# A change to a kernel

A Trainium2 kernel in raw Bass. Each change is traced through the code before it is run; then its result is given, and at the end why.

## The inputs

The reference program's inputs, by name, type and shape:

~~~text
x: float32 [16, 256, 2048]
ctx_4096: float32 [16, 256, 2048]
L0_attn_bv_q: float32 [4, 512]
L0_attn_bv_k: float32 [4, 512]
L0_attn_bv_v: float32 [4, 512]
L0_xattn_Wq: float32 [512, 256]
L0_xattn_Wk: float32 [512, 256]
L0_xattn_Wv: float32 [512, 256]
L0_xattn_Wo: float32 [256, 512]
L0_xattn_bo: float32 [256]
L0_xattn_g: float32 [1, 256, 1]
L0_ffn_router_w: float32 [4, 2048]
L0_ffn_A: float32 [4, 16, 2048]
L0_ffn_B: float32 [4, 2048, 16]
~~~

## The kernel

This version passes the check below. Parts that the changes do not touch are left out, as marked.

~~~python
from contextlib import ExitStack
import numpy as np
import concourse.bass as bass
from concourse import mybir
F32 = mybir.dt.float32
F32R = mybir.dt.float32r
ACT = mybir.ActivationFunctionType
ALU = mybir.AluOpType
AX = mybir.AxisListType
P = 128
B, T, D = 16, 256, 2048
H, HD = 4, 512
CT_, NT_, DT_ = T // P, D // P, HD // P
HID, LH, LD = 512, 8, 64
# ... lines 15 to 17 left out
AH = 4
ARW = ER + E
CH = 4
LN_EPS = 1e-5
LORA_SCALE = 16.0 / 16.0 ** 0.5
HI, LO = 0, 1
def bank_of(stage, n, m=0):
    return {"qk": 4, "x2t": 6 + n % 2, "mid": 5, "k": m, "midt": 3, "av": 6 + m,
            "et": m % 2 if n < 2 or (n == 2 and m < 2) else 6 + m % 2, "g": 5, "gated": 2, "mt": 4, "delta": 6 + n % 2, "q": n % 3, "qt": 3 + n % 2, "y": 5 + 2 * (n % 2), "yt": 6}[stage]
# ... lines 27 to 70 left out
def build(nc, x, xt, ctx, ctxt, bv_q, bv_k, bv_v, bq_col, bk_col, wqt, wkt, wvt, wot, bo, g, art, bt, out):
    with ExitStack() as stack:
        def sb(name, shape, dt=F32):
            return stack.enter_context(nc.sbuf_tensor(name, shape, dt))
        def sem(name):
            return stack.enter_context(nc.semaphore(name))
        wq = sb("wq", [P, CT_, 2, HID], F32R)
# ... lines 78 to 86 left out
        ident = sb("ident", [P, P])
        halfmask = sb("halfmask", [P, 3, P])
        pairmask = sb("pairmask", [P, P])
        before = sb("before", [P, E, E])
# ... lines 91 to 94 left out
        xa = sb("xa", [P, CT_, D])
        x2 = sb("x2", [P, CT_, D])
# ... lines 97 to 102 left out
        c_part = sb("c_part", [P, 2, CT_, D], F32R)
        ct_part = sb("ct_part", [P, NT_, 2, T], F32R)
        e_buf = sb("e_buf", [P, D])
        t_part = sb("t_part", [P, 2, 2, 512], F32R)
        m_part = sb("m_part", [P, OT_, 2, T], F32R)
        xv = sb("xv", [P, CT_, HD])
        ybuf = sb("ybuf", [P, 4, T])
# ... lines 110 to 117 left out
        kmax4 = sb("kmax4", [P, CH])
        knmax = sb("knmax", [P, 1])
        kden4 = sb("kden4", [P, CH])
        kden = sb("kden", [P, 1])
        krden = sb("krden", [P, 1])
        qmin = sb("qmin", [P, 2, LH])
        qden = sb("qden", [P, 2, LH])
        qrden = sb("qrden", [P, 2, LH])
        yss = sb("yss", [P, 2, 2])
        ln_gate = sb("ln_gate", [P, 1])
        yssm = sb("yssm", [P, 2])
        yr = sb("yr", [P, 2, 2])
        stats = sb("stats", [P, 3, CT_, CH, 6])
        mv = sb("mv", [P, 3, CT_, 2])
        ve = sb("ve", [P, 3, CT_])
        rstd = sb("rstd", [P, 3, CT_])
        nmr = sb("nmr", [P, 3, CT_])
# ... lines 135 to 142 left out
        def bank(stage, n=0, m=0):
            return ps[bank_of(stage, n, m)]
        bank_full = [sem(f"bank_full{b}") for b in range(8)]
        bank_free = [sem(f"bank_free{b}") for b in range(8)]
        def full(i, stage, n=0, m=0):
            return bank_full[bank_of(stage, n, m)], use_number(i, stage, n, m)
# ... lines 149 to 165 left out
        c_hi, c_lo = sem("c_hi"), sem("c_lo")
        ct_hi, ct_lo = sem("ct_hi"), sem("ct_lo")
        kmax_step, kmax_ready = sem("kmax_step"), sem("kmax_ready")
        kden_step, krden_ready = sem("kden_step"), sem("krden_ready")
        et_hi, g_chunk = sem("et_hi"), sem("g_chunk")
        m_hi, m_lo = sem("m_hi"), sem("m_lo")
        res_added = sem("res_added")
        ln_stats = [sem(f"ln_stats{k}") for k in range(3)]
        ln_var = [sem(f"ln_var{k}") for k in range(3)]
        ln_rstd = [sem(f"ln_rstd{k}") for k in range(3)]
        ln_nmr = [sem(f"ln_nmr{k}") for k in range(3)]
        ln_done = [sem(f"ln_done{k}") for k in range(3)]
        x1_hi, x1_lo, xv_made = sem("x1_hi"), sem("x1_lo"), sem("xv_made")
        q_min, q_sub, q_exp, q_sum, q_rden, q_norm = sem("q_min"), sem("q_sub"), sem("q_exp"), sem("q_sum"), sem("q_rden"), sem("q_norm")
        qt_hi = sem("qt_hi")
        y_made, y_square, y_guard, y_r = sem("y_made"), sem("y_square"), sem("y_guard"), sem("y_r")
        x2t_hi, mid_used = sem("x2t_hi"), sem("mid_used")
# ... lines 183 to 189 stand in the diff
        def raw_slot(kind, k):
            return raw[:, RAW.index((kind, k)) % 2, :]
# ... lines 192 to 195 left out
        def rounds(engine_type, first, heads, linear, rest):
            first()
            heads(0, False)
            with nc.Fori(1, B, engines=(engine_type,), hint_back_edge=True) as i:
                linear(i - 1, i)
                heads(i, True)
            linear(B - 1, None)
            rest(B)
# ... lines 204 to 246 left out
        def _(pe):
            mm = nc.tensor.matmul
            def free(i, stage, n=0, m=0):
                v = use_number(i, stage, n, m) - 1
                if not (isinstance(v, int) and v <= 0):
                    pe.wait_ge(bank_free[bank_of(stage, n, m)], v)
            def three(dst, stat, mov, first, last):
                mm(dst, stat(HI), mov(HI), start=first, stop=False)
                mm(dst, stat(HI), mov(LO), start=False, stop=False)
                return mm(dst, stat(LO), mov(HI), start=False, stop=last)
# ... lines 257 to 275 left out
            def av(i, h):
                pe.wait_ge(prob_ready, i * H + h + 1)
                pe.wait_ge(xn_lo, i * H + h + 1)
                for t in range(CT_):
                    free(i, "av", h, t)
                    for s in range(t + 1):
                        last = three(bank("av", h, t)[:, :], lambda p: prob_part[:, p, s + t, :],
                                     lambda p: xn_part[:, p, s, :], s == 0, s == t)
                    last.then_inc(bank_full[bank_of("av", h, t)], 1)
            def kproj(i, h, between=()):
                for c in range(CH):
                    if h == 0:
                        pe.wait_ge(c_lo, i * CH + c + 1)
                    free(i, "k", h, c)
                    for k in range(CT_):
                        last = three(bank("k", h, c)[:, :], lambda p: wk[:, k, p, h * P:(h + 1) * P],
                                     lambda p: c_part[:, p, k, c * 512:(c + 1) * 512], k == 0, k == CT_ - 1)
                    last.then_inc(bank_full[bank_of("k", h, c)], 1)
# ... lines 294 to 296 left out
            def keys_turned(i, h, c):
                pe.wait_ge(*freed(i, "k", h, c))
                free(i, "et", h, c)
                for n in range(4):
# ... lines 301 to 321 stand in the diff
                free(i, "mt", h, s)
                dst = bank("mt", h, s)
                if s == 0:
                    pe.wait_ge(*freed(i, "g", h))
                    for k in range(CT_):
                        last = nc.tensor.transpose(dst[:, k * P:(k + 1) * P], gs[:, k * P:(k + 1) * P], ident[:])
                elif s == 1:
                    for k in range(CT_):
                        last = mm(dst[:, 0:P], wv[:, k, h * P:(h + 1) * P], gt[:, k, :], start=k == 0,
                                  stop=k == CT_ - 1)
                else:
# ... lines 333 to 339 stand in the diff
                        o = (dt * CT_ + t) * P
                        last = nc.tensor.transpose(bank("x2t", j)[:, o:o + P],
                                                   x2[:, t, (2 * j + dt) * P:(2 * j + dt + 1) * P], ident[:])
                last.then_inc(bank_full[bank_of("x2t", j)], 1)
# ... lines 344 to 349 stand in the diff
                        last = three(bank("mid")[0:ARW, 0:T], lambda p: ar[:, 2 * j + dt, p, :],
# ... lines 351 to 358 stand in the diff
                for t in range(CT_):
                    last = nc.tensor.transpose(bank("midt")[:, t * P:t * P + ARW], midt[0:ARW, t * P:(t + 1) * P],
                                               ident[0:ARW, 0:ARW])
                last.then_inc(bank_full[bank_of("midt", 0)], 1)
            def gated_transpose(i):
                pe.wait_ge(gated_ready, i * 4)
                free(i, "gated")
                for t in range(CT_):
                    last = nc.tensor.transpose(bank("gated")[:, t * P:(t + 1) * P],
                                               gated[:, t, :, :].rearrange("p a e -> p (a e)"), ident[:])
                last.then_inc(bank_full[bank_of("gated", 0)], 1)
            def delta(i, ks):
                for k in ks:
                    if k == 0:
                        pe.wait_ge(*freed(i, "gated"))
                    t, c = divmod(k, CH)
                    free(i, "delta", k)
                    for p in (HI, LO):
# ... lines 377 to 394 stand in the diff
                        free(i, "qt", n)
                        for j in range(OT_):
                            last = nc.tensor.transpose(bank("qt", n)[:, j * P:(j + 1) * P],
# ... lines 398 to 403 stand in the diff
                        if n == 0:
                            pe.wait_ge(m_lo, (i + 1) * OT_)
                        pair, a = divmod(n, 2)
# ... lines 407 to 425 stand in the diff
                    return ([(s, lambda s=s: mt(i, h, s)) for s in range(3)]
                            + ([(c, lambda k=k: delta(i, [k])) for c, k in enumerate(ks)] if ffn else []))
# ... lines 428 to 436 stand in the diff
                qk(i, 1)
                if ffn:
                    mid_transpose(i)
                contexts(i, 0)
                if ffn:
# ... lines 442 to 445 left out
                qk(i, 2)
                contexts(i, 1)
                av(i, 2)
                qk(i, 3)
                kproj(i, 2, with_delta(1, range(4, 8)))
# ... lines 451 to 472 stand in the diff
                x2_turned(i, 1)
                x2_down(i)
                mid_transpose(i)
                gated_transpose(i)
                delta(i, range(8))
# ... lines 478 to 484 stand in the diff
            act.wait_ge(consts_loaded, 16 * 13)
            for v, src in enumerate((e_buf[:, :], xa[:, 1, :], vb[:])):
                for h in range(H):
                    activation(xv[:, 0, :], src[:, h * HD:(h + 1) * HD], ACT.Abs,
                               accum_out=alpha[:, v, h:h + 1]).then_inc(setup_abs, 1)
                    act.wait_ge(setup_abs, v * H + h + 1)
            def xt_split_hi(i, h):
                act.wait_ge(*raw_arrived(i, "xt", h))
                for half in range(2):
                    if not (isinstance(i, int) and i == 0 and h == 0):
                        if half == 0:
                            act.wait_ge(qk_half, i * H + h)
                        elif h > 0:
                            act.wait_ge(*full(i, "qk", h - 1))
                        else:
                            act.wait_ge(bank_full[4], use_before(i, "qk", 3))
# ... lines 501 to 547 left out
            def gt_copy(i, h):
                act.wait_ge(*full(i, "mt", h, 0))
                activation(gt[:].rearrange("p k d -> p (k d)"), bank("mt", h, 0)[:, 0:T],
                           ACT.Copy).then_inc(bank_free[4], 1)
            def m_hi_part(i, h):
                act.wait_ge(*freed(i, "mt", h, 2))
                activation(m_part[:, h, HI, :], msum, ACT.Copy).then_inc(m_hi, 1)
            def xv_split_hi(i, h):
                act.wait_ge(xv_made, i * H + h + 1)
                if h > 0:
                    act.wait_ge(*full(i, "av", h - 1, 1))
                activation(xn_part[:, HI, :, :], xv[:], ACT.Copy).then_inc(xn_hi, 1)
            def mid_copies(i):
                act.wait_ge(*full(i, "mid"))
                activation(midt[0:ARW, :], bank("mid")[0:ARW, 0:T], ACT.Copy).then_inc(bank_free[5], 1)
            def md_copy(i):
                act.wait_ge(*full(i, "midt"))
                activation(md[:], bank("midt")[:, 0:T].rearrange("p (t n) -> p t n", t=CT_)[:, :, 0:ARW],
                           ACT.Copy).then_inc(bank_free[bank_of("midt", 0)], 1)
            def gates_exp(i):
                act.wait_ge(gate_diff, i)
                activation(gexp[:], gdif[:], ACT.Exp).then_inc(gate_exp, 1)
            def gated_hi_part(i):
                act.wait_ge(*full(i, "gated"))
                activation(gated_part[:, HI, :, :].rearrange("p t n -> p (t n)"), bank("gated")[:, 0:T],
                           ACT.Copy).then_inc(gated_hi, 1)
            def x1_split_hi(i, c):
                act.wait_ge(ln_done[0], i * 8 + 2 * c + 2)
# ... lines 576 to 586 stand in the diff
                        if n >= 2 and n % 2 == 0:
                            act.wait_ge(y_made, i * (NT_ // 2) + n // 2)
# ... lines 589 to 613 stand in the diff
                        for a in range(2):
                            last = activation(ybuf[:, (2 * q + a) % 4, :], bank("y", q)[:, a * T:(a + 1) * T],
                                              ACT.Copy, scale=yr[:, q % 2, a:a + 1])
                        last.then_inc(bank_free[bank_of("y", q)], 1)
                    q, a = divmod(s - 5, 2)
                    if a == 0 and 0 <= q < NT_ // 2:
                        act.wait_ge(*full(i, "y", q))
                        if q >= 2:
                            act.wait_ge(*full(i, "yt", q - 2))
                        for a in range(2):
                            activation(ybuf[:, (2 * q + a) % 4, :], bank("y", q)[:, a * T:(a + 1) * T], ACT.Square,
                                       accum_out=yss[:, q % 2, a:a + 1]).then_inc(y_square, 1)
                    if nxt is not None and s in ahead:
# ... lines 627 to 632 stand in the diff
                        x2t_hi_parts(i, 2 * c + 1)
                    exp_keys(i, 0, [c])
# ... lines 635 to 647 stand in the diff
                g_scale(i, 0)
                if ffn:
                    gated_hi_part(i)
# ... lines 651 to 660 stand in the diff
                g_scale(i, 1)
                tanh(i, 3)
                xv_split_hi(i, 3)
                gt_copy(i, 1)
                m_hi_part(i, 1)
# ... lines 666 to 668 left out
                exp_keys(i, 3, [0, 1])
                et_hi_parts(i, 2, 2)
# ... lines 671 to 686 stand in the diff
                for c in range(CH):
# ... lines 688 to 693 stand in the diff
                md_copy(i)
                gates_exp(i)
                gated_hi_part(i)
            rounds(mybir.EngineType.Activation, first, heads, linear, rest)
        @block.gpsimd
        def _(pool):
            tt = nc.gpsimd.tensor_tensor
# ... lines 701 to 739 left out
            def ct_split_lo(i, c):
                pool.wait_ge(ct_hi, i * CH + c + 1)
                tt(ct_part[:, 4 * c:4 * c + 4, LO, :], raw_slot("ct", c).rearrange("p (k n) -> p k n", k=4),
                   ct_part[:, 4 * c:4 * c + 4, HI, :].bitcast(F32), ALU.subtract).then_inc(ct_lo, 1)
                pool.wait_ge(ct_lo, i * CH + c + 1)
                pool.sem_inc(raw_used, 1)
            def xv_make(i, h):
                pool.wait_ge(x_loaded[h], i * 16 + 16)
                if not (isinstance(i, int) and i == 0 and h == 0):
                    pool.wait_ge(xn_lo, i * H + h)
                cols = slice(h * HD, (h + 1) * HD)
                tt(xv[:], xa[:, :, cols], vb[:, cols].unsqueeze(1).to_broadcast([P, CT_, HD]),
                   ALU.mult).then_inc(xv_made, 1)
            def xv_split_lo(i, h):
                pool.wait_ge(xn_hi, i * H + h + 1)
                tt(xn_part[:, LO, :, :], xv[:], xn_part[:, HI, :, :].bitcast(F32),
                   ALU.subtract).then_inc(xn_lo, 1)
            def x1_split_lo(i, c):
                pool.wait_ge(x1_hi, i * CH + c + 1)
                tt(c_part[:, LO, :, c * 512:(c + 1) * 512], xa[:, :, c * 512:(c + 1) * 512],
                   c_part[:, HI, :, c * 512:(c + 1) * 512].bitcast(F32), ALU.subtract).then_inc(x1_lo, 1)
# ... lines 761 to 797 stand in the diff
                ct_split_lo(0, 1)
                c_split_lo(0, 0)
                ct_split_lo(0, 2)
                c_split_lo(0, 1)
                ct_split_lo(0, 3)
                c_split_lo(0, 2)
# ... lines 804 to 810 stand in the diff
            done = [0]
            def link(ins):
# ... lines 813 to 867 left out
            def ct_split_hi(i, c):
                dve.wait_ge(*raw_arrived(i, "ct", c))
                v.tensor_copy(ct_part[:, 4 * c:4 * c + 4, HI, :],
                              raw_slot("ct", c).rearrange("p (k n) -> p k n", k=4)).then_inc(ct_hi, 1)
# ... lines 872 to 882 left out
            def x2t_lo_parts(i, j):
                dve.wait_ge(x2t_hi, (i - 1) * 8 + j + 1)
                v.tensor_tensor(t_part[:, j % 2, LO, :], bank("x2t", j)[:, :],
                                t_part[:, j % 2, HI, :].bitcast(F32),
                                ALU.subtract).then_inc(bank_free[bank_of("x2t", j)], 1)
            def key_min(i, h, c):
                dve.wait_ge(*full(i, "k", h, c))
                v.tensor_reduce(kmax4[:, c:c + 1], bank("k", h, c)[:, :], AX.X, ALU.min).then_inc(kmax_step, 1)
                if c == CH - 1:
                    dve.wait_ge(kmax_step, i * 16 + h * 4 + 4)
                    v.tensor_reduce(knmax[:], kmax4[:], AX.X, ALU.min).then_inc(kmax_ready, 1)
# ... lines 894 to 902 left out
            def et_lo_parts(i, h, c):
                dve.wait_ge(et_hi, i * 16 + h * 4 + c + 1)
                v.tensor_tensor(t_part[:, c % 2, LO, :], bank("et", h, c)[:, :],
                                t_part[:, c % 2, HI, :].bitcast(F32),
                                ALU.subtract).then_inc(bank_free[bank_of("et", h, c)], 1)
            def cx_mask(i, h):
                dve.wait_ge(*full(i, "mt", h, 1))
                v.tensor_tensor(cx[:], bank("mt", h, 1)[:, 0:P], pairmask[:], ALU.mult).then_inc(bank_free[4], 1)
            def m_add(i, h):
                dve.wait_ge(*full(i, "mt", h, 2))
                v.tensor_tensor(msum, bank("mt", h, 2)[:, 0:T], bo8[:], ALU.add).then_inc(bank_free[4], 1)
            def m_lo_part(i, h):
                dve.wait_ge(m_hi, i * OT_ + h + 1)
                v.tensor_tensor(m_part[:, h, LO, :], msum, m_part[:, h, HI, :].bitcast(F32),
                                ALU.subtract).then_inc(m_lo, 1)
# ... lines 918 to 934 left out
            def ln_finish(r, w):
                dve.wait_ge(ln_rstd[w], r + 1)
                v.scalar_tensor_tensor(nmr[:, w, :], mv[:, w, :, 0], -1.0, rstd[:, w, :], ALU.mult,
                                       ALU.mult).then_inc(ln_nmr[w], 1)
                dve.wait_ge(ln_nmr[w], r + 1)
            def ln_apply(buf, w, t, cols):
                v.tensor_scalar(buf[:, t, cols], buf[:, t, cols], rstd[:, w, t:t + 1], nmr[:, w, t:t + 1],
                                ALU.mult, ALU.add).then_inc(ln_done[w], 1)
# ... lines 943 to 968 left out
            def gate_mid(i):
# ... lines 970 to 973 left out
                for t in range(CT_):
                    for a in range(2):
                        v.scalar_tensor_tensor(gated[:, t, a, :].rearrange("p (e r) -> p e r", e=E),
                                               md[:, t, 0:ER].rearrange("p (e r) -> p e r", e=E), LORA_SCALE,
                                               gdif[:, t, :].unsqueeze(2).to_broadcast([P, E, R]),
                                               ALU.mult, ALU.mult).then_inc(gated_ready, 1)
            def gated_lo_part(i):
                dve.wait_ge(gated_hi, i)
                v.tensor_tensor(gated_part[:, LO, :, :].rearrange("p t n -> p (t n)"), bank("gated")[:, 0:T],
                                gated_part[:, HI, :, :].rearrange("p t n -> p (t n)").bitcast(F32),
                                ALU.subtract).then_inc(bank_free[bank_of("gated", 0)], 1)
            def ffn_add(i, k):
                t, c = divmod(k, CH)
                cols = slice(c * 512, (c + 1) * 512)
                dve.wait_ge(*full(i, "delta", k))
                v.tensor_tensor(x2[:, t, cols], x2[:, t, cols], bank("delta", k)[:, :],
                                ALU.add).then_inc(bank_free[bank_of("delta", k)], 1)
            def ffn_stats(i, k):
# ... lines 992 to 1046 stand in the diff
                        dve.wait_ge(qt_hi, i * NT_ + n + 1)
# ... lines 1048 to 1054 stand in the diff
                        v.scalar_tensor_tensor(x2[:, 0, cols], bank("yt", q)[:, 0:T], g16[:, 0:1], xa[:, 0, cols],
                                               ALU.mult, ALU.add)
                        v.scalar_tensor_tensor(x2[:, 1, cols], bank("yt", q)[:, T:2 * T], g16[:, 1:2],
                                               xa[:, 1, cols], ALU.mult,
                                               ALU.add).then_inc(bank_free[bank_of("yt", q)], 1)
                    if a == 0 and 0 <= q < NT_ // 2 and q % 2 == 1:
                        c = q // 2
                        dve.wait_ge(*freed(i, "yt", q))
                        for t in range(CT_):
                            v.bn_stats(stats[:, 1, t, c, :], x2[:, t, c * 512:(c + 1) * 512]).then_inc(
                                ln_stats[1], 1)
                    if nxt is not None and s in ahead:
# ... lines 1067 to 1088 stand in the diff
                et_lo_parts(i, 0, 2)
                if ffn:
                    gate_mid(i)
                et_lo_parts(i, 0, 3)
                xt_split_d(i, 2)
                if ffn:
# ... lines 1095 to 1118 left out
                for c in range(CH):
# ... lines 1120 to 1122 left out
                    if c == 2:
                        m_add(i, 1)
                    if ffn:
                        ffn_add(i, 4 + c)
                        if c < 3:
                            ffn_stats(i, 4 + c)
# ... lines 1129 to 1157 stand in the diff
                for c in range(CH):
                    ct_split_hi(0, c)
                    if c == 0:
                        xt_split_d(0, 0)
            def rest(i):
                ln_finish(i - 1, 1)
# ... lines 1164 to 1170 left out
                for k in range(8):
                    ffn_add(i, k)
                    if k > 0:
# ... lines 1174 to 1180 stand in the diff
           L0_xattn_Wo, L0_xattn_bo, L0_xattn_g, L0_ffn_router_w, L0_ffn_A, L0_ffn_B):
    import concourse.bacc as bacc
# ... lines 1183 to 1211 left out
~~~

## The check

Each version is built for the chip and then run in the instruction-level simulator with its race detector on. The run must end, and the outputs must be finite and agree with the reference within bounds. A version can fail by a data race, a semaphore race, a deadlock, NaN or inf, wrong values, a read of memory that it has not written, or a refusal by the build. The simulator fills memory that was never written with NaN and refuses most reads of bytes that still belong to an earlier tile. The race detector takes semaphore waits and drains, with what follows from them, as order. Queue order serves between TensorE's matmuls and transposes, except in the row-tile case below; on another engine it does not order a compute instruction's write after an earlier compute instruction's read, whatever the distance. It also counts as data races, when nothing orders them, two engines on one PSUM bank and 32-partition quadrant, reads included; two matmuls from different row tiles of one tiling mode into one bank and quadrant; and two Pool instructions in which different Q7 cores both read or both write the same 16 partitions, the cores being counted from each operand's start partition. A wait on an engine's compute instruction covers its earlier compute instructions. Most reads of SBUF or PSUM bytes last written under another tensor's name are refused, padding included.

## Change 1, to the kernel above

~~~diff
--- before.py
+++ after.py
@@ -183,7 +183,7 @@
         gate_step, gate_diff, gate_exp, gated_ready = sem("gate_step"), sem("gate_diff"), sem("gate_exp"), sem("gated_ready")
         gated_hi, gate_norm = sem("gated_hi"), sem("gate_norm")
         gate_order = sem("gate_order")
-        delta_added = sem("delta_added")
+        x2_normed, x3_begun = sem("x2_normed"), sem("x3_begun")
         RAW = [("ct", 0), ("xt", 0), ("ct", 1), ("c", 0), ("ct", 2), ("c", 1), ("ct", 3), ("c", 2), ("c", 3),
                ("xt", 1), ("xt", 2), ("xt", 3)]
         NRAW = len(RAW)
@@ -301,21 +301,21 @@
                     last = nc.tensor.transpose(bank("et", h, c)[:, n * P:(n + 1) * P],
                                                e_buf[:, (4 * c + n) * P:(4 * c + n + 1) * P], ident[:])
                 last.then_inc(bank_full[bank_of("et", h, c)], 1)
-            def context(i, h, c):
+            def context(i, h, c, turn=None):
                 if h == 0:
                     pe.wait_ge(ct_lo, i * CH + c + 1)
                 if c == 0:
                     free(i, "g", h)
                 pe.wait_ge(*freed(i, "et", h, c))
+                if turn is not None:
+                    keys_turned(i, *turn)
                 for n in range(4):
                     last = three(bank("g", h)[:, 0:T], lambda p: t_part[:, c % 2, p, n * P:(n + 1) * P],
                                  lambda p: ct_part[:, 4 * c + n, p, :], c == 0 and n == 0, c == 3 and n == 3)
                 last.then_inc(g_chunk if c < 3 else bank_full[bank_of("g", h)], 1)
             def contexts(i, h):
-                context(i, h, 0)
-                keys_turned(i, h, 2)
-                context(i, h, 1)
-                keys_turned(i, h, 3)
+                context(i, h, 0, (h, 2))
+                context(i, h, 1, (h, 3))
                 context(i, h, 2)
                 context(i, h, 3)
             def mt(i, h, s):
@@ -333,7 +333,8 @@
                     last = mm(dst[:, 0:T], cx[:], wo[:, h, :], start=True, stop=True)
                 last.then_inc(bank_full[bank_of("mt", h, s)], 1)
             def x2_turned(i, j):
-                pe.wait_ge(ln_done[1], (i - 1) * 8 + 2 * (j // 2) + 2)
+                pe.wait_ge(ln_done[1], (i - 1) * CH + j // 2 + 1)
+                pe.wait_ge(x2_normed, (i - 1) * CH + j // 2 + 1)
                 free(i, "x2t", j)
                 for dt in range(2):
                     for t in range(CT_):
@@ -344,6 +345,8 @@
             def x2_down(i):
                 for j in range(8):
                     pe.wait_ge(*freed(i, "x2t", j))
+                    if j < 6:
+                        x2_turned(i, j + 2)
                     if j == 0:
                         free(i, "mid")
                     for dt in range(2):
@@ -351,8 +354,6 @@
                                      lambda p: t_part[:, j % 2, p, dt * T:(dt + 1) * T],
                                      j == 0 and dt == 0, j == 7 and dt == 1)
                     last.then_inc(mid_used if j < 7 else bank_full[bank_of("mid", 0)], 1)
-                    if j < 6:
-                        x2_turned(i, j + 2)
             def mid_transpose(i):
                 pe.wait_ge(*freed(i, "mid"))
                 free(i, "midt")
@@ -377,18 +378,22 @@
                         last = mm(bank("delta", k)[:, :], gated_part[:, p, t, :], b2[:, c * 512:(c + 1) * 512],
                                   start=p == HI, stop=p == LO)
                     last.then_inc(bank_full[bank_of("delta", k)], 1)
-            def linear(i):
-                for s in range(NT_ + 6):
+            def q_product(i, s):
+                if s % 4 == 0:
+                    pe.wait_ge(x1_lo, i * CH + s // 4 + 1)
+                free(i, "q", s)
+                for k in range(CT_):
+                    last = three(bank("q", s)[:, :], lambda p: c_part[:, p, k, s * P:(s + 1) * P],
+                                 lambda p: wq[:, k, p, :], k == 0, k == CT_ - 1)
+                last.then_inc(bank_full[bank_of("q", s)], 1)
+            def linear(i, nxt):
+                for s in range(3, NT_ + 7):
                     if s < NT_:
-                        if s % 4 == 0:
-                            pe.wait_ge(x1_lo, i * CH + s // 4 + 1)
-                        free(i, "q", s)
-                        for k in range(CT_):
-                            last = three(bank("q", s)[:, :], lambda p: c_part[:, p, k, s * P:(s + 1) * P],
-                                         lambda p: wq[:, k, p, :], k == 0, k == CT_ - 1)
-                        last.then_inc(bank_full[bank_of("q", s)], 1)
-                    if 1 <= s < 4:
-                        mt(i, 3, s - 1)
+                        q_product(i, s)
+                    if s == 3:
+                        mt(i, 3, 0)
+                    if s == 4:
+                        mt(i, 3, 2)
                     n = s - 3
                     if 0 <= n < NT_:
                         pe.wait_ge(q_norm, i * NT_ + n + 1)
@@ -398,6 +403,8 @@
                                                        e_buf[:, (n % 4) * 512 + j * P:(n % 4) * 512 + (j + 1) * P],
                                                        ident[:])
                         last.then_inc(bank_full[bank_of("qt", n)], 1)
+                    if s == 3:
+                        mt(i, 3, 1)
                     n = s - 4
                     if 0 <= n < NT_:
                         pe.wait_ge(*freed(i, "qt", n))
@@ -407,19 +414,21 @@
                         if a == 0:
                             free(i, "y", pair)
                         for j in range(OT_):
-                            last = three(bank("y", pair)[:, a * T:(a + 1) * T], lambda p: t_part[:, n % 2, p, j * P:(j + 1) * P],
+                            last = three(bank("y", pair)[:, a * T:(a + 1) * T],
+                                         lambda p: t_part[:, n % 2, p, j * P:(j + 1) * P],
                                          lambda p: m_part[:, j, p, :], j == 0, j == OT_ - 1)
                         last.then_inc(y_made if a == 0 else bank_full[bank_of("y", pair)], 1)
-                    n = s - 7
-                    if n >= 0 and n % 2 == 0 and n < NT_:
-                        q = n // 2
+                    q, a = divmod(s - 8, 2)
+                    if a == 0 and 0 <= q < NT_ // 2:
+                        if q == NT_ // 2 - 1 and nxt is not None:
+                            qk(nxt, 0)
                         pe.wait_ge(*freed(i, "y", q))
                         free(i, "yt", q)
                         for k in range(CT_):
                             for a in range(2):
                                 o = k * T + a * P
                                 last = nc.tensor.transpose(bank("yt", q)[:, o:o + P],
-                                                           ybuf[:, (n + a) % 4, k * P:(k + 1) * P], ident[:])
+                                                           ybuf[:, (2 * q + a) % 4, k * P:(k + 1) * P], ident[:])
                         last.then_inc(bank_full[bank_of("yt", q)], 1)
             def heads(i, ffn):
                 def with_delta(h, ks):
@@ -428,9 +437,10 @@
                 def turned_first(h):
                     keys_turned(i, h, 0)
                     keys_turned(i, h, 1)
-                qk(i, 0)
-                kproj(i, 0, [(c, lambda j=j: x2_turned(i, j)) for j, c in enumerate((2, 3))] if ffn else ())
-                if ffn:
+                kproj(i, 0)
+                if ffn:
+                    x2_turned(i, 0)
+                    x2_turned(i, 1)
                     x2_down(i)
                 av(i, 0)
                 turned_first(0)
@@ -451,22 +461,19 @@
                 av(i, 3)
                 turned_first(2)
                 kproj(i, 3)
-                context(i, 2, 0)
-                keys_turned(i, 2, 2)
-                context(i, 2, 1)
-                keys_turned(i, 2, 3)
-                context(i, 2, 2)
-                keys_turned(i, 3, 0)
-                context(i, 2, 3)
-                keys_turned(i, 3, 1)
-                context(i, 3, 0)
+                context(i, 2, 0, (2, 2))
+                context(i, 2, 1, (2, 3))
+                context(i, 2, 2, (3, 0))
+                context(i, 2, 3, (3, 1))
+                q_product(i, 0)
+                context(i, 3, 0, (3, 2))
                 mt(i, 2, 0)
-                keys_turned(i, 3, 2)
-                context(i, 3, 1)
+                context(i, 3, 1, (3, 3))
                 mt(i, 2, 1)
-                keys_turned(i, 3, 3)
+                q_product(i, 1)
                 context(i, 3, 2)
                 mt(i, 2, 2)
+                q_product(i, 2)
                 context(i, 3, 3)
             def rest(i):
                 x2_turned(i, 0)
@@ -478,7 +485,8 @@
             def first():
                 pe.wait_ge(setup_done, 1)
                 pe.wait_ge(ident_made, 2)
-            rounds(mybir.EngineType.PE, first, heads, lambda i, nxt: linear(i), rest)
+                qk(0, 0)
+            rounds(mybir.EngineType.PE, first, heads, linear, rest)
         @block.scalar
         def _(act):
             activation = nc.scalar.activation
@@ -576,11 +584,32 @@
                 act.wait_ge(*full(i, "k", 3, c))
                 activation(c_part[:, HI, :, c * 512:(c + 1) * 512], xa[:, :, c * 512:(c + 1) * 512],
                            ACT.Copy).then_inc(x1_hi, 1)
+            def x2_norm(i, c):
+                if c == 0:
+                    act.wait_ge(ln_nmr[1], i)
+                cols = slice(c * 512, (c + 1) * 512)
+                activation(x2[:, 1, cols], x2[:, 1, cols], ACT.Identity, bias=nmr[:, 1, 1:2],
+                           scale=rstd[:, 1, 1:2]).then_inc(x2_normed, 1)
+            def q_exps(i, s):
+                act.wait_ge(q_sub, i * NT_ + s + 1)
+                if s >= 4:
+                    act.wait_ge(*full(i, "qt", s - 4))
+                else:
+                    act.wait_ge(*full(i, "et", 3, s))
+                o = (s % 4) * 512
+                for h in range(AH):
+                    one = activation(e_buf[:, o + h * LD:o + (h + 1) * LD],
+                                     bank("q", s)[:, h * LD:(h + 1) * LD], ACT.Exp,
+                                     bias=qmin[:, s % 2, h:h + 1], scale=-1.0,
+                                     accum_out=qden[:, s % 2, h:h + 1])
+                one.then_inc(bank_free[bank_of("q", s)], 1)
+                rest = e_buf[:, o + AH * LD:o + 512]
+                activation(rest, rest, ACT.Exp, scale=-1.0).then_inc(q_exp, 1)
             def linear(i, nxt):
                 ahead = {4: lambda: xt_split_hi(nxt, 0), 6: lambda: c_split_hi(nxt, 0),
                          9: lambda: c_split_hi(nxt, 1), 13: lambda: c_split_hi(nxt, 2),
                          15: lambda: xv_split_hi(nxt, 0), 18: lambda: c_split_hi(nxt, 3)}
-                for s in range(NT_ + 5):
+                for s in range(3, NT_ + 5):
                     n = s - 3
                     if 0 <= n < NT_:
                         act.wait_ge(*full(i, "qt", n))
@@ -589,25 +618,14 @@
                         elif n >= 2:
                             act.wait_ge(*full(i, "y", (n - 2) // 2))
                         activation(t_part[:, n % 2, HI, :], bank("qt", n)[:, :], ACT.Copy).then_inc(qt_hi, 1)
+                    if s == 3:
+                        gt_copy(i, 3)
+                    if s == 4:
+                        m_hi_part(i, 3)
                     if s < NT_:
-                        act.wait_ge(q_sub, i * NT_ + s + 1)
-                        if s >= 4:
-                            act.wait_ge(*full(i, "qt", s - 4))
-                        o = (s % 4) * 512
-                        for h in range(AH):
-                            one = activation(e_buf[:, o + h * LD:o + (h + 1) * LD],
-                                             bank("q", s)[:, h * LD:(h + 1) * LD], ACT.Exp,
-                                             bias=qmin[:, s % 2, h:h + 1], scale=-1.0,
-                                             accum_out=qden[:, s % 2, h:h + 1])
-                        one.then_inc(bank_free[bank_of("q", s)], 1)
-                        rest = e_buf[:, o + AH * LD:o + 512]
-                        activation(rest, rest, ACT.Exp, scale=-1.0).then_inc(q_exp, 1)
-                    if s == 0:
-                        m_hi_part(i, 2)
-                    if s == 1:
-                        gt_copy(i, 3)
+                        q_exps(i, s)
                     if s == 3:
-                        m_hi_part(i, 3)
+                        x1_split_hi(i, 3)
                     q, a = divmod(s - 6, 2)
                     if a == 0 and 0 <= q < NT_ // 2:
                         act.wait_ge(y_r, i * (NT_ // 2) + q + 1)
@@ -627,6 +645,9 @@
                         ahead[s]()
             def heads(i, ffn):
                 tanh(i, 0)
+                if ffn:
+                    for c in range(CH):
+                        x2_norm(i, c)
                 for c in range(CH):
                     if ffn:
                         x2t_hi_parts(i, 2 * c)
@@ -635,13 +656,13 @@
                 if ffn:
                     mid_copies(i)
                 xt_split_hi(i, 1)
-                xv_split_hi(i, 1)
                 et_hi_parts(i, 0, 0)
                 et_hi_parts(i, 0, 1)
                 tanh(i, 1)
                 if ffn:
                     md_copy(i)
                     gates_exp(i)
+                xv_split_hi(i, 1)
                 et_hi_parts(i, 0, 2)
                 et_hi_parts(i, 0, 3)
                 xt_split_hi(i, 2)
@@ -651,10 +672,10 @@
                 gt_copy(i, 0)
                 m_hi_part(i, 0)
                 exp_keys(i, 1)
-                xv_split_hi(i, 2)
                 et_hi_parts(i, 1, 0)
                 et_hi_parts(i, 1, 1)
                 tanh(i, 2)
+                xv_split_hi(i, 2)
                 et_hi_parts(i, 1, 2)
                 et_hi_parts(i, 1, 3)
                 xt_split_hi(i, 3)
@@ -671,16 +692,19 @@
                 exp_keys(i, 3, [2])
                 et_hi_parts(i, 2, 3)
                 exp_keys(i, 3, [3])
+                x1_split_hi(i, 0)
                 et_hi_parts(i, 3, 0)
                 g_scale(i, 2)
                 et_hi_parts(i, 3, 1)
+                q_exps(i, 0)
                 gt_copy(i, 2)
-                x1_split_hi(i, 0)
                 et_hi_parts(i, 3, 2)
                 x1_split_hi(i, 1)
                 et_hi_parts(i, 3, 3)
+                q_exps(i, 1)
+                m_hi_part(i, 2)
                 x1_split_hi(i, 2)
-                x1_split_hi(i, 3)
+                q_exps(i, 2)
                 g_scale(i, 3)
             def first():
                 xt_split_hi(0, 0)
@@ -688,6 +712,8 @@
                     c_split_hi(0, c)
                 xv_split_hi(0, 0)
             def rest(i):
+                for c in range(CH):
+                    x2_norm(i, c)
                 for j in range(8):
                     x2t_hi_parts(i, j)
                 mid_copies(i)
@@ -761,37 +787,51 @@
             def root(r, which):
                 pool.wait_ge(ln_var[which], r + 1)
                 tt(rstd[:, which, :], ve[:, which, :], minus_half[:], ALU.pow).then_inc(ln_rstd[which], 1)
+            def q_normed(i, n):
+                pool.wait_ge(q_rden, i * NT_ + n + 1)
+                v = e_buf[:, (n % 4) * 512:(n % 4 + 1) * 512].rearrange("p (h d) -> p h d", h=LH)
+                tt(v, v, qrden[:, n % 2, :].unsqueeze(2).to_broadcast([P, LH, LD]),
+                   ALU.mult).then_inc(q_norm, 1)
+            def x3_norm(i):
+                pool.wait_ge(ln_nmr[2], i)
+                pool.sem_inc(x3_begun, 1)
+                for t in range(CT_):
+                    nc.gpsimd.tensor_scalar(x2[:, t, :], x2[:, t, :], rstd[:, 2, t:t + 1], nmr[:, 2, t:t + 1],
+                                            ALU.mult, ALU.add).then_inc(ln_done[2], 1)
             def linear(i, nxt):
-                ahead = {1: lambda: ct_split_lo(nxt, 0), 4: lambda: xt_split_lo(nxt, 0),
+                ahead = {3: lambda: ct_split_lo(nxt, 0), 4: lambda: xt_split_lo(nxt, 0),
                          5: lambda: ct_split_lo(nxt, 1), 6: lambda: c_split_lo(nxt, 0),
                          8: lambda: ct_split_lo(nxt, 2), 9: lambda: c_split_lo(nxt, 1),
                          11: lambda: ct_split_lo(nxt, 3), 13: lambda: c_split_lo(nxt, 2),
                          14: lambda: xv_make(nxt, 0), 15: lambda: xv_split_lo(nxt, 0),
                          18: lambda: c_split_lo(nxt, 3)}
-                for s in range(1, NT_ + 5):
+                for s in range(3, NT_ + 5):
                     q, a = divmod(s - 6, 2)
                     if a == 0 and 0 <= q < NT_ // 2:
                         pool.wait_ge(y_guard, i * (NT_ // 2) + q + 1)
                         tt(yr[:, q % 2, :], yssm[:], minus_half[:], ALU.pow).then_inc(y_r, 1)
-                    n = s - 1
-                    if n < NT_:
-                        pool.wait_ge(q_rden, i * NT_ + n + 1)
-                        v = e_buf[:, (n % 4) * 512:(n % 4 + 1) * 512].rearrange("p (h d) -> p h d", h=LH)
-                        tt(v, v, qrden[:, n % 2, :].unsqueeze(2).to_broadcast([P, LH, LD]),
-                           ALU.mult).then_inc(q_norm, 1)
+                    if s == 4:
+                        x1_split_lo(i, 3)
+                    if 2 <= s - 1 < NT_:
+                        q_normed(i, s - 1)
                     if nxt is not None and s in ahead:
                         ahead[s]()
                 root(i, 1)
             def heads(i, ffn):
                 for h in range(1, H):
+                    xv_make(i, h)
                     xt_split_lo(i, h)
-                    xv_make(i, h)
                     xv_split_lo(i, h)
                 if ffn:
                     root(i - 1, 2)
                 root(i, 0)
-                for c in range(CH):
-                    x1_split_lo(i, c)
+                if ffn:
+                    x3_norm(i)
+                x1_split_lo(i, 0)
+                x1_split_lo(i, 1)
+                q_normed(i, 0)
+                x1_split_lo(i, 2)
+                q_normed(i, 1)
             def first():
                 ct_split_lo(0, 0)
                 xt_split_lo(0, 0)
@@ -804,7 +844,10 @@
                 c_split_lo(0, 3)
                 xv_make(0, 0)
                 xv_split_lo(0, 0)
-            rounds(mybir.EngineType.Pool, first, heads, linear, lambda i: root(i - 1, 2))
+            def rest(i):
+                root(i - 1, 2)
+                x3_norm(i)
+            rounds(mybir.EngineType.Pool, first, heads, linear, rest)
         @block.vector
         def _(dve):
             v = nc.vector
@@ -992,55 +1035,56 @@
                 t, c = divmod(k, CH)
                 dve.wait_ge(*freed(i, "delta", k))
                 v.bn_stats(stats[:, 2, t, c, :], x2[:, t, c * 512:(c + 1) * 512]).then_inc(ln_stats[2], 1)
-            def ffn_norm(i):
-                ln_finish(i - 1, 2)
-                for t in range(CT_):
-                    ln_apply(x2, 2, t, slice(0, D))
+            def q_min_sub(i, s, between=None):
+                dve.wait_ge(*full(i, "q", s))
+                src = bank("q", s)[:, :].rearrange("p (h d) -> p h d", h=LH)
+                v.tensor_reduce(qmin[:, s % 2, :], src, AX.X, ALU.min).then_inc(q_min, 1)
+                if between is not None:
+                    between()
+                dve.wait_ge(q_min, i * NT_ + s + 1)
+                if s >= 4:
+                    dve.wait_ge(*full(i, "qt", s - 4))
+                else:
+                    dve.wait_ge(*full(i, "et", 3, s))
+                v.tensor_tensor(e_buf[:, (s % 4) * 512 + AH * LD:(s % 4 + 1) * 512].rearrange(
+                                    "p (h d) -> p h d", h=LH - AH), src[:, AH:LH, :],
+                                qmin[:, s % 2, AH:LH].unsqueeze(2).to_broadcast([P, LH - AH, LD]),
+                                ALU.subtract).then_inc(q_sub, 1)
+            def q_sums(i, n):
+                dve.wait_ge(q_exp, i * NT_ + n + 1)
+                v.tensor_reduce(qden[:, n % 2, AH:LH],
+                                e_buf[:, (n % 4) * 512 + AH * LD:(n % 4 + 1) * 512].rearrange(
+                                    "p (h d) -> p h d", h=LH - AH), AX.X, ALU.add).then_inc(q_sum, 1)
+            def q_factors(i, n):
+                dve.wait_ge(q_sum, i * NT_ + n + 1)
+                if n >= 2:
+                    dve.wait_ge(q_norm, i * NT_ + n - 1)
+                v.reciprocal(qrden[:, n % 2, :], qden[:, n % 2, :]).then_inc(q_rden, 1)
             def x2_norm(i, c):
-                for t in range(CT_):
-                    ln_apply(x2, 1, t, slice(c * 512, (c + 1) * 512))
+                ln_apply(x2, 1, 0, slice(c * 512, (c + 1) * 512))
             def linear(i, nxt):
-                ahead = {1: lambda: ct_split_hi(nxt, 0), 4: lambda: xt_split_d(nxt, 0),
+                ahead = {3: lambda: ct_split_hi(nxt, 0), 4: lambda: xt_split_d(nxt, 0),
                          5: lambda: ct_split_hi(nxt, 1), 8: lambda: ct_split_hi(nxt, 2),
                          11: lambda: ct_split_hi(nxt, 3)}
-                for s in range(NT_ + 7):
+                for s in range(3, NT_ + 8):
+                    def between():
+                        q, a = divmod(s - 6, 2)
+                        if a == 0 and 0 <= q < NT_ // 2:
+                            dve.wait_ge(y_square, i * NT_ + 2 * q + 2)
+                            if q > 0:
+                                dve.wait_ge(y_r, i * (NT_ // 2) + q)
+                            v.tensor_scalar(yssm[:], yss[:, q % 2, :], 1e-24, None, ALU.max).then_inc(y_guard, 1)
+                        if s == 4:
+                            m_add(i, 3)
+                        if s - 1 < NT_:
+                            q_sums(i, s - 1)
                     if s < NT_:
-                        dve.wait_ge(*full(i, "q", s))
-                        src = bank("q", s)[:, :].rearrange("p (h d) -> p h d", h=LH)
-                        v.tensor_reduce(qmin[:, s % 2, :], src, AX.X, ALU.min).then_inc(q_min, 1)
-                    q, a = divmod(s - 6, 2)
-                    if a == 0 and 0 <= q < NT_ // 2:
-                        dve.wait_ge(y_square, i * NT_ + 2 * q + 2)
-                        if q > 0:
-                            dve.wait_ge(y_r, i * (NT_ // 2) + q)
-                        v.tensor_scalar(yssm[:], yss[:, q % 2, :], 1e-24, None, ALU.max).then_inc(y_guard, 1)
-                    n = s - 1
-                    if 0 <= n < NT_:
-                        dve.wait_ge(q_exp, i * NT_ + n + 1)
-                        v.tensor_reduce(qden[:, n % 2, AH:LH],
-                                        e_buf[:, (n % 4) * 512 + AH * LD:(n % 4 + 1) * 512].rearrange(
-                                            "p (h d) -> p h d", h=LH - AH), AX.X, ALU.add).then_inc(q_sum, 1)
-                    if s < NT_:
-                        dve.wait_ge(q_min, i * NT_ + s + 1)
-                        if s >= 4:
-                            dve.wait_ge(*full(i, "qt", s - 4))
-                        v.tensor_tensor(e_buf[:, (s % 4) * 512 + AH * LD:(s % 4 + 1) * 512].rearrange(
-                                            "p (h d) -> p h d", h=LH - AH), src[:, AH:LH, :],
-                                        qmin[:, s % 2, AH:LH].unsqueeze(2).to_broadcast([P, LH - AH, LD]),
-                                        ALU.subtract).then_inc(q_sub, 1)
-                    if 0 <= n < NT_:
-                        dve.wait_ge(q_sum, i * NT_ + n + 1)
-                        if n >= 2:
-                            dve.wait_ge(q_norm, i * NT_ + n - 1)
-                        v.reciprocal(qrden[:, n % 2, :], qden[:, n % 2, :]).then_inc(q_rden, 1)
-                    if s == 0:
-                        m_add(i, 2)
-                    if s == 1:
-                        m_lo_part(i, 2)
-                    if s == 2:
-                        cx_mask(i, 3)
-                    if s == 3:
-                        m_add(i, 3)
+                        q_min_sub(i, s, between)
+                    else:
+                        between()
+                    if s - 1 < NT_:
+                        q_factors(i, s - 1)
+                    if s == 4:
                         m_lo_part(i, 3)
                     n = s - 3
                     if 0 <= n < NT_:
@@ -1048,7 +1092,9 @@
                         v.tensor_tensor(t_part[:, n % 2, LO, :], bank("qt", n)[:, :],
                                         t_part[:, n % 2, HI, :].bitcast(F32),
                                         ALU.subtract).then_inc(bank_free[bank_of("qt", n)], 1)
-                    q, a = divmod(s - 8, 2)
+                    if s == 3:
+                        cx_mask(i, 3)
+                    q, a = divmod(s - 9, 2)
                     if a == 0 and 0 <= q < NT_ // 2:
                         cols = slice(q * T, (q + 1) * T)
                         dve.wait_ge(*full(i, "yt", q))
@@ -1067,22 +1113,21 @@
                         ahead[s]()
                 ln_prepare(i, 1)
             def heads(i, ffn):
+                probs(i, 0)
                 if ffn:
                     ln_finish(i - 1, 1)
-                    for c in range(CH):
+                for c in range(CH):
+                    if ffn:
                         x2_norm(i, c)
-                probs(i, 0)
-                for c in range(CH):
                     key_min(i, 0, c)
                 if ffn:
-                    for c in range(CH):
-                        x2t_lo_parts(i, 2 * c)
-                        x2t_lo_parts(i, 2 * c + 1)
+                    for j in range(8):
+                        x2t_lo_parts(i, j)
                 xt_split_d(i, 1)
                 key_sum(i, 0)
-                residual(i, 0)
                 et_lo_parts(i, 0, 0)
                 et_lo_parts(i, 0, 1)
+                residual(i, 0)
                 probs(i, 1)
                 if ffn:
                     gates(i)
@@ -1129,29 +1174,42 @@
                 m_lo_part(i, 1)
                 if ffn:
                     ffn_stats(i, 7)
+                et_lo_parts(i, 2, 0)
+                et_lo_parts(i, 2, 1)
                 residual(i, 3)
                 ln_prepare(i, 0)
                 key_sum(i, 2)
                 if ffn:
                     ln_prepare(i - 1, 2)
-                et_lo_parts(i, 2, 0)
-                et_lo_parts(i, 2, 1)
+                key_min(i, 3, 0)
+                key_min(i, 3, 1)
                 ln_finish(i, 0)
-                for c in range(CH):
-                    key_min(i, 3, c)
-                for c in range(CH):
+                for t in range(CT_):
+                    ln_apply(xa, 0, t, slice(0, 512))
+                key_min(i, 3, 2)
+                key_min(i, 3, 3)
+                if ffn:
+                    ln_finish(i - 1, 2)
+                for c in range(1, CH):
                     for t in range(CT_):
                         ln_apply(xa, 0, t, slice(c * 512, (c + 1) * 512))
-                    if c < 2:
-                        et_lo_parts(i, 2, 2 + c)
+                    if c < 3:
+                        et_lo_parts(i, 2, 1 + c)
                 et_lo_parts(i, 3, 0)
                 key_sum(i, 3)
-                if ffn:
-                    ffn_norm(i)
+                q_min_sub(i, 0)
                 et_lo_parts(i, 3, 1)
                 cx_mask(i, 2)
+                q_sums(i, 0)
                 et_lo_parts(i, 3, 2)
+                q_factors(i, 0)
+                q_min_sub(i, 1)
+                m_add(i, 2)
                 et_lo_parts(i, 3, 3)
+                q_sums(i, 1)
+                m_lo_part(i, 2)
+                q_factors(i, 1)
+                q_min_sub(i, 2)
                 if ffn:
                     dve.wait_ge(stored, i * 16 * CT_)
             def first():
@@ -1174,7 +1232,7 @@
                         ffn_stats(i, k - 1)
                 ffn_stats(i, 7)
                 ln_prepare(i - 1, 2)
-                ffn_norm(i)
+                ln_finish(i - 1, 2)
             dve.wait_ge(ident_made, 2)
             rounds(mybir.EngineType.DVE, first, heads, linear, rest)
 def kernel(x, ctx_4096, L0_attn_bv_q, L0_attn_bv_k, L0_attn_bv_v, L0_xattn_Wq, L0_xattn_Wk, L0_xattn_Wv,
~~~

### Trace

1. Hunks in order.
 - Semaphores: `delta_added` goes; `x2_normed` and `x3_begun` come.
 - PE: `context` takes a `turn`, so `keys_turned` runs after the et wait and before the matmuls (t_part, banks 0/1/6/7). `x2_turned` waits on two counts. `x2_down` turns j+2 before the mid matmuls of j.
 - PE: `q_product` split off (banks 0, 1, 2), with q 0..2 moved into heads; mt(3,·) rearranged in bank 4; yt one trip later; qk(nxt,0) moved into linear.
 - ACT: `x2_norm` for x2[:,1]; `q_exps` 0..2 in heads; x1 and xv splits moved.
 - Pool: `q_normed`, `x3_norm` (x2, ln_done[2]), x1_split_lo(3) at s=4, xv_make before xt_split_lo.
 - DVE: `q_min_sub`, `q_sums`, `q_factors`; x2_norm keeps t=0; LN3 apply leaves DVE; residuals and et_lo moved.

2. Semaphore names. Nothing printed uses `delta_added`, and `x3_begun` has an increment but no wait, so it blocks nothing. Any unprinted use of `delta_added` cannot be judged.

3. LN2 split. DVE increments ln_done[1] once per c, four per batch. PE waits `(i - 1) * CH + j // 2 + 1`: for i=1, j=0 gives 1, j=7 gives 4; for i=16, j=7 gives 64. x2_normed counts the same way on ACT. ACT waits ln_nmr[1] >= i, and `ln_finish(i-1, 1)` raises it to i after waiting for Pool's rstd. The wait on that DVE instruction covers the earlier residual writes and bn_stats reads of x2[:,1]. Could ffn_add overwrite x2[:,1] too early? It waits for delta, which PE issues after waiting x2_normed. Closed.

4. LN3 on Pool. Operands are SBUF with [P,1] scalars; no PSUM. The wait `ln_nmr[2], i` orders nmr, rstd and all DVE writes and statistics of x2. This matters because the race detector takes semaphore waits and drains, not Pool's queue order, as order; here the root's result returns through a DVE wait. Two increments per batch match the old count. DVE waits `stored, i * 16 * CT_` before linear rewrites x2, and the next root on rstd[:,2] follows a later DVE `ln_prepare`. The rest path waits for 16, supplied by `ln_finish(i - 1, 2)`. Closed.

5. Bank order. Bank 0 sees et(2,0), k(3,0), q(0), as before; banks 1 and 2 still end heads with k(3,c), then q. Bank 4: mt(3,0), mt(3,1) at s=3, mt(3,2) at s=4 before qt(1), as before. qt(0) is bank 3. qk(nxt,0) at s=22 follows qt(15) at s=18, bank 4's last use. yt(7) is bank 6, so swapping it with qk disturbs no count. et(3,0) and et(3,1) use 6 and 7 after et(2,2) and et(2,3), whose frees the enclosing context has already awaited.

6. Does the tail of heads deadlock? PE: context(2,3) with turn (3,1), q0, context(3,0) with (3,2), mt(2,0), context(3,1) with (3,3), mt(2,1), q1, context(3,2), mt(2,2), q2, context(3,3). q0 needs x1_lo: DVE's first two applies, ACT x1_split_hi(0), Pool after root(0) and x3_norm. x3_norm needs DVE's ln_finish(2), which follows key_min(3,3), and PE finished kproj(3) earlier. DVE reaches q_min_sub(0) after et_lo(3,0); ACT issues et_hi(3,1) before q_exps(0), so et_lo(3,1) follows and context(3,1) proceeds. cx_mask(2) needs mt(2,1), whose gt_copy(2) follows q_exps(0). q_min_sub(1) meets q1; m_add(2) meets mt(2,2), which needs only et_lo(3,2) and cx. et_hi(3,3) precedes q_exps(1). q_min_sub(2) meets q2. g_scale(3) follows context(3,3). No cycle.

7. Trips s=3 and s=4. PE q3, mt(3,0), qt(0), mt(3,1); ACT copies qt(0), then gt, then q_exps(3); DVE subtracts q3, handles qt(0), then masks cx. At s=4, m_add(3) sits between q_min and q_sub of 4, and PE issued q4 and mt(3,2) before it. ACT waits for qt(1), which needs that m_add and q_norm(1), made in heads. Then m_hi, m_lo and y(0). Pool makes x1_lo(3) at s=4, well before q12. It runs.

8. e_buf reuse. q 0..3 overwrite the chunks of keys 3; both ACT and DVE wait `full(i, "et", 3, s)`. Chunk s covers exactly the four transposes of keys_turned(3,s). From s=4 they wait for qt(s-4). Closed.

9. Small q buffers. q_min_sub(2) rewrites qmin[:,0] after q_sums(0) waited for ACT's q_exp(0). ACT writes qden[:,0] for s=2 after q_sub(2), which DVE issued after reciprocal(0). qrden[:,0] for n=2 waits `q_norm, i*NT_ + 1`. Pool covers n=0, 1 in heads and 2..15 at s=3..16, no gap or repeat. DVE at s=16 takes q_sums(15) through the else branch. Closed.

10. msum: m_lo(2) reads it and m_add(3) rewrites it on DVE, where queue order is not enough. q_sub(2) is issued after m_lo(2), ACT's q_exp(2) follows q_sub(2), and DVE waits for that at s=3. Ordered.

11. ct_part. `ct_split_hi` waits only for raw data. At s=3 DVE has waited for q(3), issued by PE after context(3,3), so all readers are done. Chunk 0 of the next batch is safe.

12. ybuf and yt. ACT's square q at s=2q+5 waits yt(q-2), issued at PE s=2q+4, which needs ACT's s=2q+2. The last yt is at s=22 (range end 23) and its DVE use at s=23 (range end 24). Closed.

13. t_part is the sharp place. Earlier, full et(h,2) followed context(h,0) on PE; now keys_turned(h,2) comes before those matmuls, and keys_turned(3,0) before context(2,2). So full et no longer protects the slot, and `et_hi_parts` must wait on `g_chunk`. Likewise `x2t_hi_parts` must wait on `mid_used`. Both helpers are left out. The increments `last.then_inc(g_chunk if c < 3 ...)` and `mid_used if j < 7` are printed, and the analogous linear code waits explicitly on `y_made` although queue order already covered it. For et(3,1), `g_scale(i, 2)` on ACT waits for all of g(2); et(3,0) has only the unseen wait.

14. Moved xv work. xv_make(h) waits xn_lo of h-1. xv_split_hi(1) comes after gates_exp; gate_diff comes from DVE after probs(1), which needs qk(1), not xn(1). av(1) comes later. residual(0) after et_lo(0,1) delays banks 6 and 7 only, while et(0,·) uses 0 and 1. No cycle.

15. Weighing. No printed line gives a certain fault. The riskiest new access is ACT's write of t_part slot 0 for et(3,0) beside context(2,2); only the unseen `g_chunk` wait can close it, and a race there is the main alternative. Next is Pool's in-place x3_norm, closed by `pool.wait_ge(ln_nmr[2], i)` and the stored wait. The forecast is a pass.

Verdict before the run: it passes the check (chance of passing: 75 in 100).

### Result

The version passed the check.

## Why change 1 passed

A near version deadlocked:

~~~text
DeadlockException: Deadlock detected!
simulate(): machine quiescent with 16 timeline(s) still parked — deadlock:
  Core 0: ACT waits for PE, PE waits for ACT.
  The program has branches, so an instruction said to be still to come may never run.
  Core 0: ACT is stuck at I-3349 (Activation, kernel.py:617): bank_full4 (Sem104) is 15 and must be >= 17. PE I-881 (Matmult, kernel.py:328) adds 1 on each pass of its loop, and PE is stuck in that loop at I-923; 34 more instructions would add to it.
  Core 0: PE is stuck at I-923 (Matmult, kernel.py:401): bank_free4 (Sem112) is 15 and must be >= 16. ACT I-3336 (Activation, kernel.py:555) adds 1 on each pass of its loop, and ACT i
~~~

From that version to this one (the hunks that bear on the fault; 4 others are left out):

~~~diff
--- before.py
+++ after.py
@@ -392,6 +391,8 @@
                     if s < NT_:
                         q_product(i, s)
-                    if s < 6:
-                        mt(i, 3, s - 3)
+                    if s == 3:
+                        mt(i, 3, 0)
+                    if s == 4:
+                        mt(i, 3, 2)
                     n = s - 3
                     if 0 <= n < NT_:
@@ -403,4 +404,6 @@
                                                        ident[:])
                         last.then_inc(bank_full[bank_of("qt", n)], 1)
+                    if s == 3:
+                        mt(i, 3, 1)
                     n = s - 4
                     if 0 <= n < NT_:
@@ -616,11 +619,12 @@
                             act.wait_ge(*full(i, "y", (n - 2) // 2))
                         activation(t_part[:, n % 2, HI, :], bank("qt", n)[:, :], ACT.Copy).then_inc(qt_hi, 1)
+                    if s == 3:
+                        gt_copy(i, 3)
+                    if s == 4:
+                        m_hi_part(i, 3)
                     if s < NT_:
                         q_exps(i, s)
                     if s == 3:
-                        gt_copy(i, 3)
                         x1_split_hi(i, 3)
-                    if s == 5:
-                        m_hi_part(i, 3)
                     q, a = divmod(s - 6, 2)
                     if a == 0 and 0 <= q < NT_ // 2:
@@ -1069,4 +1075,6 @@
                                 dve.wait_ge(y_r, i * (NT_ // 2) + q)
                             v.tensor_scalar(yssm[:], yss[:, q % 2, :], 1e-24, None, ALU.max).then_inc(y_guard, 1)
+                        if s == 4:
+                            m_add(i, 3)
                         if s - 1 < NT_:
                             q_sums(i, s - 1)
@@ -1078,7 +1086,4 @@
                         q_factors(i, s - 1)
                     if s == 4:
-                        cx_mask(i, 3)
-                    if s == 5:
-                        m_add(i, 3)
                         m_lo_part(i, 3)
                     n = s - 3
@@ -1088,4 +1093,6 @@
                                         t_part[:, n % 2, HI, :].bitcast(F32),
                                         ALU.subtract).then_inc(bank_free[bank_of("qt", n)], 1)
+                    if s == 3:
+                        cx_mask(i, 3)
                     q, a = divmod(s - 9, 2)
                     if a == 0 and 0 <= q < NT_ // 2:
~~~

The tightest place is bank 4, shared by `mt` and odd `qt`. In the first batch the four qk and the nine mt of heads 0 to 2, interleaved, take its uses 1 to 13; then come mt(3,0) 14, mt(3,1) 15, mt(3,2) 16 and qt(1) 17. `use_number` is unprinted, but the message's thresholds fit this count.

The near version issued `mt(i, 3, s - 3)` for s = 3, 4, 5, so mt(3,2) came at s=5, after qt(1) at s=4. PE stopped at qt(1): `bank_free4` 15, needed 16, the release of a use that PE itself had still to issue. ACT waited for qt(1) as full count 17, with 15 present.

Here `if s == 4:` / `mt(i, 3, 2)` stands before qt(1), and mt(3,1) has moved to s=3. The consumers moved too: `cx_mask(i, 3)` at s=3, and `m_add(i, 3)` inside `between()` at s=4. Left at s=5, m_add would follow the wait for q(5), which PE issues only after qt(1): the same circle (not run). The rule comes from the code and the message: an in-order engine must issue the numbered uses of a bank in order.

The `x2_norm` calls in ACT's `rest` are needed too: without them `x2_normed` would end at 60 against the 61 to 64 awaited (not run).

On a chip. No chip run of this version is shown, and a pass in the simulator leaves that open.

The trace in hindsight. The forecast was right. Steps 5 and 7 decided it: they put mt(3,0), mt(3,1) and mt(3,2) before qt(1), and `m_add(3)` between q_min and q_sub of 4; the near version had mt(3,2) and `m_add(3)` only at s=5, after qt(1). The recount agrees: `x2_normed` 64 for the last wait, qt(15) at s=18, qk(nxt,0) at s=22, last yt use at s=23, Pool's n = 2..15 at s=3..16.

Step 5 rested on the unprinted `use_number`, and step 13 on the unseen waits in `et_hi_parts` and `x2t_hi_parts`. The pass, with the race detector on, settles the step 13 doubt for the simulator. Step 15 ranked that t_part access above bank 4; the near run shows that bank 4 was as delicate. Step 3 left ACT's `rest` calls unmentioned.

To carry over. When work on a bank shared by two stages is moved between loop trips, list that bank's uses in PE issue order against their use numbers. Then check that each consumer is reached on its own engine before any wait that depends on the next use.
